# A change to a kernel

A Trainium2 kernel in Tile. Each change is traced through the code before it is run; then its result is given, and at the end why.

## The inputs

From the reference program:

~~~python
kernel_name = 'mk_seq_preln_d1_jaxref_r4_29c9e0'
_drawn_inputs = setup_inputs
def setup_inputs(seed: int=0):
    np.random.seed(seed)
    _w = jnp.asarray
    def _L0_attn_setup():
        import jax, jax.numpy as jnp
        import numpy as np
        NUM_HEADS = 16
        def _l2_normalize_complex(z):
            n = jnp.sqrt(jnp.sum(jnp.abs(z) ** 2, axis=-1, keepdims=True))
            return z / n
        key = jax.random.key(seed)
        k1, k2, k3, k4 = jax.random.split(key, 4)
        B, S, D = (4, 1024, 512)
        scale = 1.0 / np.sqrt(D)
        return {'x': jax.random.normal(k1, (B, S, D), dtype=jnp.float32), 'W_q': jax.random.normal(k2, (D, D), dtype=jnp.float32) * scale, 'W_kv': jax.random.normal(k3, (D, D), dtype=jnp.float32) * scale, 'W_o': jax.random.normal(k4, (D, D), dtype=jnp.float32) * scale}
    _L0_attn_in = _L0_attn_setup()
    def _L0_ffn_setup():
        import jax, jax.numpy as jnp
        import numpy as np
        B, S, H, I = (1, 64, 512, 1536)
        def _quantized_matmul(x, w, scale):
            wq = w.astype(jnp.float8_e4m3fn).astype(x.dtype)
            y = jnp.einsum('bsi,io->bso', x, wq)
            return y * scale
        key = jax.random.key(seed)
        ks = jax.random.split(key, 7)
        return {'x': jax.random.normal(ks[0], (B, S, H), dtype=jnp.float32), 'gate_w': jax.random.normal(ks[1], (H, I), dtype=jnp.float32) * 0.02, 'up_w': jax.random.normal(ks[2], (H, I), dtype=jnp.float32) * 0.02, 'down_w': jax.random.normal(ks[3], (I, H), dtype=jnp.float32) * 0.02, 'gate_scale': jax.random.uniform(ks[4], (I,), dtype=jnp.float32, minval=0.5, maxval=1.5), 'up_scale': jax.random.uniform(ks[5], (I,), dtype=jnp.float32, minval=0.5, maxval=1.5), 'down_scale': jax.random.uniform(ks[6], (H,), dtype=jnp.float32, minval=0.5, maxval=1.5)}
    _L0_ffn_in = _L0_ffn_setup()
    _d = {'L0_attn_x': _L0_attn_in['x'], 'L0_attn_W_q': _L0_attn_in['W_q'], 'L0_attn_W_kv': _L0_attn_in['W_kv'], 'L0_attn_W_o': _L0_attn_in['W_o'], 'L0_ffn_gate_w': _L0_ffn_in['gate_w'], 'L0_ffn_up_w': _L0_ffn_in['up_w'], 'L0_ffn_down_w': _L0_ffn_in['down_w'], 'L0_ffn_gate_scale': _L0_ffn_in['gate_scale'], 'L0_ffn_up_scale': _L0_ffn_in['up_scale'], 'L0_ffn_down_scale': _L0_ffn_in['down_scale']}
    _x0 = _d['L0_attn_x']
    _d['L0_attn_x'] = jax.random.normal(jax.random.fold_in(jax.random.key(seed), 1), (4, 512, 512), dtype=_x0.dtype)
    del _x0
    return _d
def setup_inputs(seed=0):
    import zlib
    import numpy as np
    out = dict(_drawn_inputs(seed))
    spreads = {}
    factors = {}
    for name, (base, spread) in spreads.items():
        noise = np.random.default_rng([zlib.crc32(name.encode()), seed]).standard_normal(out[name].shape)
        drawn = base * np.exp(spread * noise) if base else spread * noise
        out[name] = jnp.asarray(drawn.astype(out[name].dtype))
    for name, factor in factors.items():
        out[name] = (out[name] * factor).astype(out[name].dtype)
    return out
~~~

## The kernel

This version passes the check below.

~~~python
from contextlib import ExitStack
import concourse.bass as bass
import concourse.tile as tile
from concourse import mybir
from concourse._compat import with_exitstack
F32 = mybir.dt.float32
I32 = mybir.dt.int32
F32R = mybir.dt.float32r
AF = mybir.ActivationFunctionType
ALU = mybir.AluOpType
AX = mybir.AxisListType
PSUM = bass.MemoryType.PSUM
P = 128
HD = 32
HK = HD // 2
EPS = 1e-5
E4M3_MIN_NORMAL = 2.0**-6
E4M3_OVERFLOW = 464.0
ROUNDER = 1.5 * 2.0**20
DOWN = 2.0**-40
HUGE = 3.0e38
@with_exitstack
def tile_fft_attention_then_fp8_ffn(
    ctx: ExitStack,
    tc: tile.TileContext,
    x: bass.AP,
    w_q: bass.AP,
    w_kv: bass.AP,
    w_oT: bass.AP,
    gate_w: bass.AP,
    up_w: bass.AP,
    down_w: bass.AP,
    gate_scale: bass.AP,
    up_scale: bass.AP,
    down_scale: bass.AP,
    tables: bass.AP,
    out: bass.AP,
):
    nc = tc.nc
    B, S, D = x.shape
    FF = gate_w.shape[1]
    H = D // HD
    KC = D // P
    MC = FF // P
    TC = S // P
    NB = FF // S
    ctx.enter_context(tc.manual_schedule())
    const = ctx.enter_context(tc.tile_pool(name="const", bufs=1))
    big = ctx.enter_context(tc.tile_pool(name="big", bufs=6))
    work = ctx.enter_context(tc.tile_pool(name="work", bufs=2))
    ps = ctx.enter_context(tc.tile_pool(name="ps", bufs=2, space=PSUM))
    dram = ctx.enter_context(tc.tile_pool(name="dram", bufs=1, space=bass.MemoryType.DRAM))
    chunks = [(b, c) for b in range(B) for c in range(TC)]
    N = len(chunks)
    tab = const.tile([P, 5, P], F32, name="tab")
    nc.sync.dma_start(tab[:, :2, :], tables[:, :2, :])
    fwd, ident, inv, tri, ones = (tab[:, i, :] for i in range(5))
    xt = {}
    def load_x(i):
        b, c = chunks[i]
        t = work.tile([P, D], F32, tag="x", name=f"x_{b}_{c}", bufs=6)
        nc.sync.dma_start(t, x[b, c * P : (c + 1) * P, :])
        xt[i] = t
    def big_tile(name, dtype=F32):
        return big.tile([P, KC, D], dtype, tag="big", name=name)
    raw = []
    for i, w in enumerate((w_q, w_kv, w_oT)):
        t = big_tile(f"raw{i}")
        for j in range(KC):
            nc.sync.dma_start(t[:, j, :], w[j * P : (j + 1) * P, :])
            if (i, j) == (0, 1):
                load_x(0)
        raw.append(t)
        if i == 0:
            load_x(1)
        elif i == 1:
            nc.sync.dma_start(tab[:, 2:, :], tables[:, 2:, :])
            load_x(2)
    gus = const.tile([P, 2, MC], F32, name="gus")
    dsc = const.tile([P, D], F32, name="dsc")
    nc.scalar.dma_start(gus[:, 0, :], gate_scale)
    nc.scalar.dma_start(gus[:, 1, :], up_scale)
    nc.scalar.dma_start(dsc, down_scale.partition_broadcast(P))
    nhalf = const.tile([P, H], F32, name="nhalf")
    nc.gpsimd.memset(nhalf, -0.5)
    tri_r = const.tile([P, P], F32R, name="tri_r")
    ones_r = const.tile([P, P], F32R, name="ones_r")
    wg = const.tile([P, KC, FF], F32R, name="wg")
    wu = const.tile([P, KC, FF], F32R, name="wu")
    wd = const.tile([P, MC, D], F32R, name="wd")
    y_all = dram.tile([B, TC, P, D], F32, name="y_all")
    wq = big_tile("wq")
    wkv = big_tile("wkv")
    wo = big_tile("wo")
    def fold_in(w, r):
        pw = [ps.tile([P, D], F32, tag="acc", name=f"pw{i}", bufs=4) for i in range(KC)]
        for j in range(KC):
            for i in range(KC):
                nc.tensor.matmul(
                    pw[i][:, j * P : (j + 1) * P],
                    lhsT=r[:, j, i * P : (i + 1) * P],
                    rhs=fwd,
                    start=True,
                    stop=True,
                )
        for i in range(KC):
            (nc.scalar.copy, nc.vector.tensor_copy)[i % 2](w[:, i, :], pw[i])
    def fold_out(w, r):
        for j in range(KC):
            pw = ps.tile([P, D], F32, tag="acc", name="pw", bufs=4)
            nc.tensor.matmul(pw, lhsT=inv, rhs=r[:, j, :], start=True, stop=True)
            nc.scalar.copy(w[:, j, :], pw)
    QN = 1024
    QH = QN // D
    units = []
    for n in range(NB):
        for dst, src in ((wg, gate_w), (wu, up_w), (wd, down_w)):
            for k in range(0, KC, QH):
                if src is down_w:
                    to = dst[:, n * KC + k : n * KC + k + QH, :]
                else:
                    to = dst[:, k : k + QH, n * D : (n + 1) * D]
                units.append((to, src, n, k))
    staged = {}
    quant = {}
    def load_unit(u):
        _, src, n, k = units[u]
        if k == 0:
            t = big_tile("rawf")
            if src is down_w:
                rows = src[n * KC * P : (n + 1) * KC * P, :]
            else:
                rows = src[:, n * D : (n + 1) * D]
            nc.sync.dma_start(t, rows.rearrange("(k p) n -> p k n", p=P))
            staged[u] = staged[u + 1] = t
    def quant_abs(u):
        if u >= len(units):
            return
        k = units[u][3]
        w = staged[u][:, k : k + QH, :]
        a = work.tile([P, QH, D], F32, tag="qa", name=f"qa_{u}")
        nc.scalar.activation(a, w, AF.Abs, scale=DOWN)
        quant[u] = (w, a)
    def quant_step(u):
        if u not in quant:
            return
        w, a = quant[u]
        m = work.tile([P, QH, D], F32, tag="qm", name=f"qm_{u}", bufs=1)
        nc.vector.tensor_scalar(
            m.bitcast(I32), a.bitcast(I32), 0x7F800000, None, ALU.bitwise_and
        )
        nc.gpsimd.tensor_scalar(a, a, -E4M3_OVERFLOW * DOWN, HUGE, ALU.add, ALU.mult)
        quant[u] = (w, a, m)
    def quant_floor(u):
        if u in quant:
            _, a, m = quant[u]
            nc.vector.scalar_tensor_tensor(m, a, E4M3_MIN_NORMAL * DOWN, m, ALU.max, ALU.max)
    def quant_round(u):
        if u in quant:
            w, a, m = quant.pop(u)
            nc.vector.scalar_tensor_tensor(a, m, ROUNDER / DOWN, w, ALU.mult, ALU.add)
            nc.vector.scalar_tensor_tensor(
                units[u][0], m, -ROUNDER / DOWN, a, ALU.mult, ALU.add
            )
    def stats(src, name):
        st = work.tile([P, 6], F32, tag="st6", name=f"st_{name}", bufs=3)
        nc.vector.bn_stats(st, src)
        mv = work.tile([P, 2], F32, tag="mv", name=f"mv_{name}", bufs=5)
        nc.vector.bn_aggr(mv, st)
        rstd = work.tile([P, 1], F32, tag="rstd", name=f"rstd_{name}", bufs=5)
        nc.gpsimd.tensor_scalar(rstd, mv[:, 1:2], EPS, None, ALU.add)
        nc.gpsimd.tensor_tensor(rstd, rstd, nhalf[:, 0:1], ALU.pow)
        return mv, rstd
    def normed(src, mv_rstd, name):
        mv, rstd = mv_rstd
        xn = work.tile([P, D], F32, tag="xn", name=f"xn_{name}", bufs=3)
        nc.vector.tensor_scalar(xn, src, mv[:, 0:1], rstd, ALU.subtract, ALU.mult)
        return xn
    def transpose(src, name):
        pt = ps.tile([P, KC, P], F32, tag="tp", name=f"pt_{name}")
        for k in range(KC):
            nc.tensor.transpose(pt[:, k, :], src[:, k * P : (k + 1) * P], ident)
        return pt
    def heads(t):
        return t.rearrange("p (h f) -> p h f", f=HD)
    st_x, xns, xnTs, pqs, rns, qns, kns, sums, cums, qvs, qvTs, pos = ({} for _ in range(12))
    def nm(i):
        return "%d_%d" % chunks[i]
    def x_stats(i):
        st_x[i] = stats(xt[i], f"a{nm(i)}")
    def x_norm(i):
        xns[i] = normed(xt[i], st_x.pop(i), f"a{nm(i)}")
    def x_transpose(i):
        pt = transpose(xns.pop(i), f"a{nm(i)}")
        xnTs[i] = work.tile([P, KC, P], F32, tag="T", name=f"xnT_{nm(i)}", bufs=3)
        nc.scalar.copy(xnTs[i], pt)
    def spectrum(i, j):
        if j == 1:
            pqs[i] = {}
        pq = ps.tile([P, D], F32, tag="acc", name=f"pq{j}_{nm(i)}", bufs=4)
        w = (wq, wkv)[j]
        for k in range(KC):
            nc.tensor.matmul(
                pq, lhsT=xnTs[i][:, k, :], rhs=w[:, k, :], start=k == 0, stop=k == KC - 1
            )
        pqs[i][j] = pq
    def norms(i, j):
        sq = work.tile([P, D], F32, tag="tmp", name=f"sq{j}_{nm(i)}")
        nc.scalar.activation(sq, pqs[i][j], AF.Square)
        ss = work.tile([P, H], F32, tag=f"ss{j}", name=f"ss{j}_{nm(i)}")
        nc.vector.tensor_reduce(ss, heads(sq), AX.X, ALU.add)
        rns[i, j] = work.tile([P, H], F32, tag=f"rn{j}", name=f"rn{j}_{nm(i)}")
        nc.gpsimd.tensor_tensor(rns[i, j], ss, nhalf, ALU.pow)
    def scaled(i, j, t):
        nc.vector.tensor_tensor(
            heads(t),
            heads(pqs[i][j]),
            rns[i, j].unsqueeze(2).to_broadcast([P, H, HD]),
            ALU.mult,
        )
    def k_scaled(i):
        kn = work.tile([P, D], F32, tag="kn", name=f"kn_{nm(i)}", bufs=3)
        scaled(i, 1, kn)
        kh = work.tile([P, D], F32R, tag="kh", name=f"kh_{nm(i)}", bufs=3)
        kl = work.tile([P, D], F32R, tag="kl", name=f"kl_{nm(i)}", bufs=3)
        nc.scalar.copy(kh, kn)
        kns[i] = (kn, kh, kl)
    def k_low(i):
        kn, kh, kl = kns[i]
        nc.vector.tensor_tensor(kl, kn, kh.bitcast(F32), ALU.subtract)
    def q_scaled(i):
        qns[i] = work.tile([P, D], F32, tag="qn", name=f"qn_{nm(i)}")
        scaled(i, 0, qns[i])
    def k_sum(i):
        c = chunks[i][1]
        if c == 0:
            sums[i + 1] = kns[i]
        elif c + 1 < TC:
            s = work.tile([P, D], F32, tag="ksum", name=f"ksum_{nm(i)}")
            nc.gpsimd.tensor_tensor(s, sums[i][0], kns[i][0], ALU.add)
            sh = work.tile([P, D], F32R, tag="sh", name=f"sh_{nm(i)}")
            sl = work.tile([P, D], F32R, tag="sl", name=f"sl_{nm(i)}")
            nc.scalar.copy(sh, s)
            sums[i + 1] = (s, sh, sl)
    def k_sum_low(i):
        if 0 < chunks[i][1] < TC - 1:
            s, sh, sl = sums[i + 1]
            nc.vector.tensor_tensor(sl, s, sh.bitcast(F32), ALU.subtract)
    def running(i):
        cum = ps.tile([P, D], F32, tag="b", name=f"cum_{nm(i)}")
        parts = [(tri_r, v) for v in kns[i][1:]]
        if chunks[i][1] > 0:
            parts = [(ones_r, v) for v in sums[i][1:]] + parts
        for n, (w, v) in enumerate(parts):
            nc.tensor.matmul(cum, lhsT=w, rhs=v, start=n == 0, stop=n == len(parts) - 1)
        cums[i] = cum
    def products(i):
        qn, cum = qns.pop(i), cums.pop(i)
        qv = work.tile([P, D], F32, tag="qv", name=f"qv_{nm(i)}")
        cross = work.tile([P, D], F32, tag="cross", name=f"cross_{nm(i)}", bufs=1)
        qh, ch, xh = heads(qn), heads(cum), heads(cross)
        nc.vector.tensor_tensor(qv, qn, cum, ALU.mult)
        nc.vector.tensor_tensor(xh[:, :, :HK], qh[:, :, :HK], ch[:, :, HK:], ALU.mult)
        nc.vector.tensor_tensor(xh[:, :, HK:], qh[:, :, HK:], ch[:, :, :HK], ALU.mult)
        qvs[i] = (qv, cross)
    def combined(i):
        qv, cross = qvs[i]
        vh, xh = heads(qv), heads(cross)
        nc.gpsimd.tensor_tensor(
            vh[:, :, 1:HK], vh[:, :, 1:HK], vh[:, :, HK + 1 :], ALU.subtract
        )
        nc.gpsimd.tensor_tensor(
            vh[:, :, HK + 1 :], xh[:, :, 1:HK], xh[:, :, HK + 1 :], ALU.add
        )
    def v_transpose(i):
        pt = transpose(qvs.pop(i)[0], f"v{nm(i)}")
        qvTs[i] = work.tile([P, KC, P], F32, tag="T", name=f"qvT_{nm(i)}", bufs=3)
        nc.scalar.copy(qvTs[i], pt)
    def project(i):
        po = ps.tile([P, D], F32, tag="b", name=f"po_{nm(i)}")
        qvT = qvTs.pop(i)
        for k in range(KC):
            nc.tensor.matmul(
                po, lhsT=qvT[:, k, :], rhs=wo[:, k, :], start=k == 0, stop=k == KC - 1
            )
        pos[i] = po
    def finish(i):
        b, c = chunks[i]
        y = xt.pop(i)
        nc.vector.tensor_tensor(y, pos.pop(i), y, ALU.add)
        nc.sync.dma_start(y_all[b, c], y)
    ys, yhs, yls, st_y = {}, {}, {}, {}
    def load_y(b):
        ys[b] = big_tile(f"ys_{b}")
        nc.sync.dma_start(ys[b], y_all[b].rearrange("c p d -> p c d"))
    def y_stats(b, c):
        st_y[b, c] = stats(ys[b][:, c, :], f"f{b}_{c}")
    def y_norm(b, c):
        if c == 0:
            yhs[b] = big_tile(f"yh_{b}", F32R)
            yls[b] = big_tile(f"yl_{b}", F32R)
        xns["y", b, c] = normed(ys[b][:, c, :], st_y.pop((b, c)), f"f{b}_{c}")
    def y_transpose(b, c):
        pt = transpose(xns.pop(("y", b, c)), f"f{b}_{c}")
        s = slice(c * P, (c + 1) * P)
        hi, lo = yhs[b][:, :, s], yls[b][:, :, s]
        nc.scalar.copy(hi, pt)
        nc.vector.tensor_tensor(lo, pt, hi.bitcast(F32), ALU.subtract)
    def ffn(b, on_pe, behind):
        yh, yl = yhs.pop(b), yls.pop(b)
        y = ys.pop(b)
        fused = {}
        pd = []
        for m in range(MC + 1):
            if m < MC:
                pgu = []
                for j, w in enumerate((wg, wu)):
                    p = ps.tile([P, S], F32, tag="b", name=f"gu{j}_{b}_{m}")
                    for k in range(KC):
                        for v in (yh, yl):
                            nc.tensor.matmul(
                                p,
                                lhsT=w[:, k, m * P : (m + 1) * P],
                                rhs=v[:, k, :],
                                start=k == 0 and v is yh,
                                stop=k == KC - 1 and v is yl,
                            )
                    pgu.append(p)
                g = work.tile([P, S], F32, tag="tmp", name=f"g_{b}_{m}")
                nc.scalar.activation(g, pgu[0], AF.Silu, scale=gus[:, 0, m : m + 1])
                f = work.tile([P, S], F32, tag="qn", name=f"f_{b}_{m}")
                nc.vector.scalar_tensor_tensor(
                    f, pgu[1], gus[:, 1, m : m + 1], g, ALU.mult, ALU.mult
                )
                fh = work.tile([P, S], F32R, tag="kh", name=f"fh_{b}_{m}", bufs=3)
                fl = work.tile([P, S], F32R, tag="kl", name=f"fl_{b}_{m}", bufs=3)
                nc.scalar.copy(fh, f)
                nc.vector.tensor_tensor(fl, f, fh.bitcast(F32), ALU.subtract)
                fused[m] = (fh, fl)
                on_pe(m)
            if m > 0:
                for c in range(TC):
                    if m == 1:
                        pd.append(ps.tile([P, D], F32, tag="acc", name=f"pd_{b}_{c}", bufs=4))
                    for v in fused[m - 1]:
                        nc.tensor.matmul(
                            pd[c],
                            lhsT=v[:, c * P : (c + 1) * P],
                            rhs=wd[:, m - 1, :],
                            start=m == 1 and v is fused[m - 1][0],
                            stop=m == MC and v is fused[m - 1][1],
                        )
            if m < MC:
                behind(m)
        for c in range(TC):
            o = work.tile([P, D], F32, tag="x", name=f"o_{b}_{c}", bufs=6)
            nc.vector.tensor_tensor(o, pd[c], dsc, ALU.mult)
            nc.gpsimd.tensor_tensor(o, o, y[:, c, :], ALU.add)
            nc.sync.dma_start(out[b, c * P : (c + 1) * P, :], o)
    U1 = 12
    def at(f, i, *more):
        if 0 <= i < N:
            f(i, *more)
    x_stats(0)
    x_norm(0)
    fold_in(wq, raw[0])
    x_transpose(0)
    x_stats(1)
    x_norm(1)
    fold_in(wkv, raw[1])
    nc.vector.tensor_copy(tri_r, tri)
    nc.vector.tensor_copy(ones_r, ones)
    Y0 = N - TC
    for i in range(N):
        u = i - 1
        yc = 2 * (i - Y0)
        at(spectrum, i, 1)
        if i == 0:
            fold_out(wo, raw[2])
        if i < U1:
            load_unit(i)
        if i == Y0 - 2:
            load_y(0)
        at(finish, i - 3)
        at(load_x, i + 3)
        at(q_scaled, i - 1)
        at(k_scaled, i - 1)
        at(k_sum, i - 1)
        at(k_low, i - 1)
        if u < U1:
            quant_step(u)
        at(norms, i, 1)
        at(x_transpose, i + 1)
        at(v_transpose, i - 2)
        for c in range(max(yc, 0), min(yc + 2, TC)):
            y_stats(0, c)
        for c in range(max(yc - 4, 0), min(yc - 2, TC)):
            y_transpose(0, c)
        at(x_stats, i + 2)
        at(spectrum, i, 0)
        at(k_sum_low, i - 1)
        if u < U1:
            quant_floor(u)
            quant_round(u)
        if u + 1 < U1:
            quant_abs(u + 1)
        at(norms, i, 0)
        at(running, i - 1)
        at(x_norm, i + 2)
        for c in range(max(yc - 2, 0), min(yc, TC)):
            y_norm(0, c)
        at(products, i - 1)
        at(combined, i - 1)
        at(project, i - 2)
    for u in range(U1, len(units)):
        load_unit(u)
    finish(N - 3)
    q_scaled(N - 1)
    k_scaled(N - 1)
    k_low(N - 1)
    for b in range(B):
        def on_pe(m, b=b):
            if b == 0 and m == 0:
                v_transpose(N - 2)
                running(N - 1)
                products(N - 1)
                combined(N - 1)
                project(N - 2)
            if b == 0 and m == 1:
                finish(N - 2)
                v_transpose(N - 1)
            c = m - 8
            if b + 1 < B and 0 <= c < TC:
                y_transpose(b + 1, c)
        def behind(m, b=b):
            if b == 0:
                if m == 1:
                    project(N - 1)
                    finish(N - 1)
                u = U1 + m - 1
                if u - 1 >= U1:
                    quant_floor(u - 1)
                    quant_round(u - 1)
                if U1 <= u < len(units):
                    quant_abs(u)
                    quant_step(u)
            if b + 1 < B:
                if m == 4:
                    load_y(b + 1)
                if 0 <= m - 7 < TC:
                    y_norm(b + 1, m - 7)
                if 0 <= m - 6 < TC:
                    y_stats(b + 1, m - 6)
        ffn(b, on_pe, behind)
def _tables():
    import numpy as np
    n = np.arange(HD)[:, None]
    k = np.arange(1, HK)[None, :]
    a = 2.0 * np.pi * ((n * k) % HD) / HD
    one, alt = np.ones((HD, 1)), 1.0 - 2.0 * (n % 2)
    rt = 1.0 / np.sqrt(HD)
    fwd = np.concatenate([one * rt, np.cos(a) / 4, alt * rt, np.sin(a) / 4], axis=1)
    inv = np.concatenate([one, np.cos(a), alt, np.sin(a)], axis=1) / HD
    t = np.zeros((P, 5, P), np.float32)
    t[:, 0] = np.kron(np.eye(P // HD), fwd)
    t[:, 1] = np.eye(P)
    t[:, 2] = np.kron(np.eye(P // HD), inv)
    t[:, 3] = np.triu(np.ones((P, P)))
    t[:, 4] = 1.0
    return t
def kernel(**inputs):
    import numpy as np
    import concourse.bacc as bacc
    from concourse.bass_utils import run_bass_kernel_spmd
    def chunked(v):
        return np.ascontiguousarray(np.asarray(v).reshape(-1, P).T)
    given = {k: np.asarray(v) for k, v in inputs.items()}
    sent = {
        "x": given["L0_attn_x"],
        "w_q": given["L0_attn_W_q"],
        "w_kv": given["L0_attn_W_kv"],
        "w_oT": given["L0_attn_W_o"].T,
        "gate_w": given["L0_ffn_gate_w"],
        "up_w": given["L0_ffn_up_w"],
        "down_w": given["L0_ffn_down_w"],
        "gate_scale": chunked(given["L0_ffn_gate_scale"]),
        "up_scale": chunked(given["L0_ffn_up_scale"]),
        "down_scale": given["L0_ffn_down_scale"],
        "tables": _tables(),
    }
    nc = bacc.Bacc("TRN2", target_bir_lowering=False, num_devices=1)
    arrays, args = {}, []
    for name, a in sent.items():
        a = np.ascontiguousarray(a)
        arrays[f"in_{name}"] = a
        args.append(
            nc.dram_tensor(f"in_{name}", a.shape, mybir.dt.from_np(a.dtype), kind="ExternalInput").ap()
        )
    args.append(nc.dram_tensor("out_0", given["L0_attn_x"].shape, F32, kind="ExternalOutput").ap())
    with tile.TileContext(nc) as tc:
        tile_fft_attention_then_fp8_ffn(tc, *args)
    r = run_bass_kernel_spmd(nc, [arrays], core_ids=[0])
    return r.results[0]["out_0"]
~~~

## The check

Each version is built for the chip and then run in the instruction-level simulator with its race detector on. The run must end, and the outputs must be finite and agree with the reference within bounds. A version can fail by a data race, a semaphore race, a deadlock, NaN or inf, wrong values, a read of memory that it has not written, or a refusal by the build. The simulator fills memory that was never written with NaN and refuses most reads of bytes that still belong to an earlier tile. Tile gives a tile its slot at its first write; tiles of one tag take their slots in the order in which the code first writes them, while other ready work may be reordered; a deadlock over slots is found when the kernel is built.

## Change 1, to the kernel above

~~~diff
--- before.py
+++ after.py
@@ -155,13 +155,15 @@
         if u in quant:
             _, a, m = quant[u]
             nc.vector.scalar_tensor_tensor(m, a, E4M3_MIN_NORMAL * DOWN, m, ALU.max, ALU.max)
-    def quant_round(u):
+    def quant_round(u, part=None):
         if u in quant:
-            w, a, m = quant.pop(u)
-            nc.vector.scalar_tensor_tensor(a, m, ROUNDER / DOWN, w, ALU.mult, ALU.add)
-            nc.vector.scalar_tensor_tensor(
-                units[u][0], m, -ROUNDER / DOWN, a, ALU.mult, ALU.add
-            )
+            w, a, m = quant[u]
+            if part != 1:
+                nc.vector.scalar_tensor_tensor(a, m, ROUNDER / DOWN, w, ALU.mult, ALU.add)
+            if part != 0:
+                nc.vector.scalar_tensor_tensor(
+                    units[u][0], m, -ROUNDER / DOWN, a, ALU.mult, ALU.add
+                )
     def stats(src, name):
         st = work.tile([P, 6], F32, tag="st6", name=f"st_{name}", bufs=3)
         nc.vector.bn_stats(st, src)
@@ -183,7 +185,9 @@
         return pt
     def heads(t):
         return t.rearrange("p (h f) -> p h f", f=HD)
-    st_x, xns, xnTs, pqs, rns, qns, kns, sums, cums, qvs, qvTs, pos = ({} for _ in range(12))
+    st_x, xns, xnTs, pqs, sss, rns, qns, kns, sums, cums, qvs, qvTs, pos = (
+        {} for _ in range(13)
+    )
     def nm(i):
         return "%d_%d" % chunks[i]
     def x_stats(i):
@@ -204,13 +208,15 @@
                 pq, lhsT=xnTs[i][:, k, :], rhs=w[:, k, :], start=k == 0, stop=k == KC - 1
             )
         pqs[i][j] = pq
-    def norms(i, j):
+    def squares(i, j):
         sq = work.tile([P, D], F32, tag="tmp", name=f"sq{j}_{nm(i)}")
         nc.scalar.activation(sq, pqs[i][j], AF.Square)
         ss = work.tile([P, H], F32, tag=f"ss{j}", name=f"ss{j}_{nm(i)}")
         nc.vector.tensor_reduce(ss, heads(sq), AX.X, ALU.add)
+        sss[i, j] = ss
+    def norms(i, j):
         rns[i, j] = work.tile([P, H], F32, tag=f"rn{j}", name=f"rn{j}_{nm(i)}")
-        nc.gpsimd.tensor_tensor(rns[i, j], ss, nhalf, ALU.pow)
+        nc.gpsimd.tensor_tensor(rns[i, j], sss.pop((i, j)), nhalf, ALU.pow)
     def scaled(i, j, t):
         nc.vector.tensor_tensor(
             heads(t),
@@ -306,7 +312,7 @@
         hi, lo = yhs[b][:, :, s], yls[b][:, :, s]
         nc.scalar.copy(hi, pt)
         nc.vector.tensor_tensor(lo, pt, hi.bitcast(F32), ALU.subtract)
-    def ffn(b, on_pe, behind):
+    def ffn(b, on_pe, between, behind):
         yh, yl = yhs.pop(b), yls.pop(b)
         y = ys.pop(b)
         fused = {}
@@ -335,6 +341,7 @@
                 fh = work.tile([P, S], F32R, tag="kh", name=f"fh_{b}_{m}", bufs=3)
                 fl = work.tile([P, S], F32R, tag="kl", name=f"fl_{b}_{m}", bufs=3)
                 nc.scalar.copy(fh, f)
+                between(m)
                 nc.vector.tensor_tensor(fl, f, fh.bitcast(F32), ALU.subtract)
                 fused[m] = (fh, fl)
                 on_pe(m)
@@ -371,53 +378,73 @@
     nc.vector.tensor_copy(tri_r, tri)
     nc.vector.tensor_copy(ones_r, ones)
     Y0 = N - TC
+    turn = [0] + list(range(2, U1 + 1))
     for i in range(N):
-        u = i - 1
+        u = turn.index(i) if i in turn else None
         yc = 2 * (i - Y0)
         at(spectrum, i, 1)
         if i == 0:
+            load_unit(0)
             fold_out(wo, raw[2])
-        if i < U1:
-            load_unit(i)
+            squares(0, 1)
+            quant_abs(0)
         if i == Y0 - 2:
             load_y(0)
         at(finish, i - 3)
         at(load_x, i + 3)
-        at(q_scaled, i - 1)
         at(k_scaled, i - 1)
         at(k_sum, i - 1)
+        if u:
+            quant_step(u)
         at(k_low, i - 1)
-        if u < U1:
-            quant_step(u)
+        if i > 0:
+            squares(i, 1)
         at(norms, i, 1)
         at(x_transpose, i + 1)
         at(v_transpose, i - 2)
-        for c in range(max(yc, 0), min(yc + 2, TC)):
-            y_stats(0, c)
         for c in range(max(yc - 4, 0), min(yc - 2, TC)):
             y_transpose(0, c)
         at(x_stats, i + 2)
+        for c in range(max(yc, 0), min(yc + 2, TC)):
+            y_stats(0, c)
+        at(q_scaled, i - 1)
         at(spectrum, i, 0)
         at(k_sum_low, i - 1)
-        if u < U1:
+        if u:
             quant_floor(u)
             quant_round(u)
-        if u + 1 < U1:
-            quant_abs(u + 1)
-        at(norms, i, 0)
+        squares(i, 0)
         at(running, i - 1)
         at(x_norm, i + 2)
         for c in range(max(yc - 2, 0), min(yc, TC)):
             y_norm(0, c)
         at(products, i - 1)
         at(combined, i - 1)
+        norms(i, 0)
+        if u == 0:
+            quant_step(u)
+            quant_floor(u)
+            quant_round(u)
+        if i + 1 in turn:
+            u = turn.index(i + 1)
+            load_unit(u)
+            quant_abs(u)
         at(project, i - 2)
     for u in range(U1, len(units)):
         load_unit(u)
     finish(N - 3)
-    q_scaled(N - 1)
     k_scaled(N - 1)
     k_low(N - 1)
+    q_scaled(N - 1)
+    parts = []
+    for u in range(U1, len(units)):
+        parts += [(quant_step, u), (quant_floor, u), (quant_round, u, 0), (quant_round, u, 1)]
+    def next_part():
+        if parts:
+            f, *of = parts.pop(0)
+            if f is quant_step:
+                quant_abs(of[0])
+            f(*of)
     for b in range(B):
         def on_pe(m, b=b):
             if b == 0 and m == 0:
@@ -432,18 +459,17 @@
             c = m - 8
             if b + 1 < B and 0 <= c < TC:
                 y_transpose(b + 1, c)
+        def between(m, b=b):
+            if b == 0 and m > 0:
+                next_part()
         def behind(m, b=b):
             if b == 0:
                 if m == 1:
                     project(N - 1)
                     finish(N - 1)
-                u = U1 + m - 1
-                if u - 1 >= U1:
-                    quant_floor(u - 1)
-                    quant_round(u - 1)
-                if U1 <= u < len(units):
-                    quant_abs(u)
-                    quant_step(u)
+                if m > 0:
+                    next_part()
+                    next_part()
             if b + 1 < B:
                 if m == 4:
                     load_y(b + 1)
@@ -451,7 +477,7 @@
                     y_norm(b + 1, m - 7)
                 if 0 <= m - 6 < TC:
                     y_stats(b + 1, m - 6)
-        ffn(b, on_pe, behind)
+        ffn(b, on_pe, between, behind)
 def _tables():
     import numpy as np
     n = np.arange(HD)[:, None]
~~~

### Trace

1. The diff by hunks.
 - `quant_round(u, part=None)` stops popping `quant` and can issue one half at a time (tags `qa`, `qm`, tile `rawf`).
 - A dict `sss` is added. `norms` is split into `squares` (tags `tmp`, `ss0/ss1`) and `norms` (`rn0/rn1`, GpSimd pow).
 - `ffn` takes `between`, called after `nc.scalar.copy(fh, f)` and before the `fl` subtract.
 - The main loop has `turn`. `load_unit(0)` goes ahead of `fold_out`, later loads go to the trip's end, and `q_scaled`, `y_stats`, `quant_abs` and `quant_step` move.
 - The tail puts `q_scaled(N-1)` last and builds a list `parts`. `next_part` runs one part from `between` and two from `behind`.

2. Constants: B=4, S=D=512, FF=1536, so KC=4, MC=12, TC=4, NB=3, N=16, H=16. QN=1024 gives QH=2. There are 3·3·2 = 18 units, U1=12 and Y0=12. An even unit loads one `rawf` tile shared with the next odd unit. The tag `big` has 6 slots.

3. Main loop turns: `turn = [0, 2, ..., 12]`, 12 entries.
 - i=0: u=0. `quant_abs(0)` follows the load, and step, floor and round run at the end.
 - i=1: u is None, so `if u:` skips. At its end `turn.index(2)` = 1, `load_unit(1)` does nothing since k=2 and `staged[1]` exists, and `quant_abs(1)` makes the pair.
 - i=2: step, floor and round of unit 1, then load and abs of unit 2.
 - i=12: u=11, its last work. i=13 is not in `turn`.
 Each unit 0..11 gets one `quant_step`, so unpacking `w, a = quant[u]` never meets a triple. Removing the pop changes only Python membership.

4. Is `ss` written before `pow` reads it? `squares(0,1)` comes before `norms(0,1)`. For i>0, `if i > 0: squares(i, 1)` stands directly before it. `squares(i,0)` precedes `norms(i,0)`. Each key is popped once. Both `rn` tiles are written in trip i and read in trip i+1 by `k_scaled` and `q_scaled`. The operands are SBUF fp32 as before, so GpSimd touches no PSUM.

5. PSUM tag `acc`, 4 slots. At i=0, pq1 holds one and the four `pw` of `fold_out` rotate through three, each freed by its scalar copy, which is ahead of the Square in the ScalarE stream. In a middle trip, pq1 and pq0 of i-1 and pq1 of i are live. `k_scaled` and the moved `q_scaled` then release the older two, and the latter precedes `spectrum(i, 0)`. At most four are ever live. `products(i-1)` comes after `q_scaled(i-1)`, so `qns` is filled.

6. Tag `big` in the main loop. raw0..2, wq and wkv take five slots, and rawf(0) now takes the sixth. `wo` then needs raw0's slot, whose readers are the matmuls of `fold_in(wq, raw[0])`, already earlier on TensorE. That closes. `rawf` for units 2, 4, 6, 8 and 10 load at the ends of trips 2, 4, 6, 8 and 10. `load_y(0)` comes in trip 10, before rawf(10). With wq, wkv and wo resident there are three others, at most rawf(8), ys_0 and rawf(10) together. yh_0 and yl_0 are first written by `y_transpose(0, 0)` at i=14 (yc=4), after unit 11's round at i=12. That gives wq, wkv, wo, ys_0, yh_0, yl_0: exactly six.

7. Small tags. `qa` has 2 slots: `quant_abs(u+1)` follows `quant_round(u)`. `qm` has 1: each step comes after the previous unit's second half. In `parts` the order step, floor, round 0, round 1 keeps this too.

8. The tail loads: units 12, 14 and 16 are loaded at once after the loop. rawf(12) and rawf(14) take the slots of wq and wkv, free after `spectrum(15, 0)`. rawf(16) waits on the sync queue for `wo`, last read by `project(N - 1)` in `behind(1)`. Nothing before that needs a DMA queued behind it, so it clears.

9. Part numbering. Six units times four is 24: unit 12 has 0-3, 13 has 4-7, 14 has 8-11, 15 has 12-15, 16 has 16-19, 17 has 20-23. Trip m≥1 of `ffn(0)` runs 3(m-1) in `between` and the next two in `behind`.
 - m=1: 0 | 1, 2.
 - m=3: 6 | 7, 8. rawf(12) is released.
 - m=6: 15 | 16, 17. rawf(14) is released.
 - m=8: 21 | 22, 23.
 Weights in time? wg and wu columns from 1024 (units 12-15) are needed at m=8 and done by part 15. wd chunk 8 (unit 16, done at m=7) is needed at m=9, and wd chunk 10 (unit 17, m=8) at m=11. Order of values holds.

10. Do the `big` slots hold for batch 1? `load_y(1)` in `behind(4)` takes rawf(12)'s slot. Live then: ys_0, yh_0, yl_0, rawf(14), rawf(16), ys_1. In `on_pe(8)`, c=0 and `y_transpose(1, 0)` issues `nc.scalar.copy(hi, pt)`, the first write of yh_1, which takes rawf(14)'s slot. Then `nc.vector.tensor_tensor(lo, pt, ...)` first writes yl_1, the seventh tile. ys_0 is read by the output adds after m=12, yh_0 and yl_0 by matmuls up to m=11, and ys_1 by later `y_norm`. Only rawf(16) could give way.

11. When is rawf(16) last read? Part 22, `quant_round(17, 0)`, reads `w` in `nc.vector.scalar_tensor_tensor(a, m, ROUNDER / DOWN, w, ...)`. It is issued in `behind(8)`, after `on_pe(8)` of the same trip. Both the `lo` subtract and part 22 are VectorE instructions, and `tc.manual_schedule()` is in force, which by its name keeps code order on each engine. The subtract then waits for a release that needs an instruction behind it on its own strict FIFO queue. In the removed code unit 17 was rounded in `behind(7)` (u-1 = 17 at m=7), one call before `on_pe(8)`.

12. Could another order escape it? Only if the builder moved part 22 ahead of the subtract. What `manual_schedule` permits is not printed, so some doubt stays. With code order the cycle is certain and is found while slots are allotted, before any value is computed.

13. Weighing: names, operands, PSUM slots and weight timing close. The one open fault is the `big` slot for yl_1 at m=8, blocked by rawf(16) until part 22. The forecast is a deadlock found at build.

Verdict before the run: it deadlocks (chance of passing: 10 in 100).

### Result

The version deadlocked.

~~~text
DeadlockException: Deadlock detected!
Tile yl_1_1896 (needed by I-1939, InstTensorTensor from kernel.py::314) is waiting for a slot of tag 'big' of pool 'big' (bufs=6); all of that tag's slots are held by rawf_1521, yh_0_1334, yh_1_1895, yl_0_1335, ys_0_995, ys_1_1763.
If the tiles on a line above must be live at the same time, raise bufs= for their tag or give some of them another tag.
  line 526, in kernel: with tile.TileContext(nc) as tc:
~~~

## Trying a fix

Steps 10 and 11 found this fault: yl_1_1896 is step 10's seventh tile, I-1939 its `lo` subtract, and rawf_1521 the unit-16 load kept by part 22. The repair tried issues part 22 before `on_pe(8)`; starting `between` at m=0 moves every part one place earlier.

~~~diff
--- before.py
+++ after.py
@@ -461,5 +461,5 @@
                 y_transpose(b + 1, c)
         def between(m, b=b):
-            if b == 0 and m > 0:
+            if b == 0:
                 next_part()
         def behind(m, b=b):
~~~

Part 0 now runs at m=0; trip m then runs part 3m-2 in `between` and 3m-1, 3m in `behind`. Part 22 falls in `between(8)`, ahead of the yl_1 subtract on VectorE, so rawf(16) can be released. Part 0 needs rawf(12), whose slot is already freed by earlier matmuls, not by work behind it. Part 23 still finishes wd before m=11. The remaining risk is a second fault hidden by the deadlock. Chance of passing: 88 in 100.

The patched version passed the check.

The run confirms that the deadlock is gone and that no second fault the check can see lay behind it; the patched version was not run on a chip. The patch cures the fault and adds no tile or slot. All of the change's slicing stays; it gives up only the part-free trip m=0, where the `fl` subtract now stands behind unit 12's first part on VectorE.

## Why change 1 failed

The deciding rule: under `tc.manual_schedule()` a slot's release must not depend on an instruction written behind the waiting one on the same engine. As a general rule it is inferred from the code; in this case the message and the patched run bear it out. A release written later on another engine does no harm by itself, so long as it does not in turn need the waiting instruction or one behind it, as the load of rawf(16) on the sync queue shows. Before the change, unit 17 was rounded in `behind(7)`, one call ahead of the transpose.

On a chip. The build stops while the instructions are being ordered, so no program exists and nothing reaches a chip.

The trace in hindsight. The forecast was right, and by the real cause; steps 10 and 11 decided it. Step 9 has one false statement: "m=6: 15 | 16, 17. rawf(14) is released." The last read of that tile is `quant_round(15, 0)`, part 14, in `behind(5)`, so the release is at m=5; the finding does not depend on it. Step 12 left open what `manual_schedule` permits; the result settles it for this case, since the build did not move part 22 ahead of the subtract. The trace named no second fault, and the patched version showed none.

To carry over. When a change spreads work over more loop trips under a manual schedule, number the pieces and find the trip of the last read of each staged tile; compare it with the first write of the tile that must take its slot, down to the order of the calls inside one trip and the engine on which each instruction runs.
